# A change to a kernel

A Trainium2 kernel in raw Bass. Each change is traced through the code before it is run; then its result is given, and at the end why.

## The inputs

The reference program's inputs, by name, type and shape:

~~~text
x: float32 [32, 56, 512]
ctx_4096: float32 [32, 1500, 512]
L0_xattn_Wq: float32 [512, 512]
L0_xattn_bq: float32 [512]
L0_xattn_Wk: float32 [512, 512]
L0_xattn_bk: float32 [512]
L0_ffn_sign: float32 [512, 512]
L0_ffn_scale: float32 []
~~~

## The kernel

This version passes the check below. Parts that the changes do not touch are left out, as marked.

~~~python
from contextlib import ExitStack
import concourse.bass as bass
from concourse import mybir
F32 = mybir.dt.float32
F32R = mybir.dt.float32r
ALU = mybir.AluOpType
ACT = mybir.ActivationFunctionType
AX_X = mybir.AxisListType.X
HALF = 64
QUAD = 32
QUADS = 4
GROUPS = 3
AHEAD = 11
EARLY = 6
LOW = -1e30
def xattn_ffn_kernel(nc, x, ctx_in, Wq, bq, Wk, bk, sign, scale, out):
    B, T, D = x.shape
    S = ctx_in.shape[1]
    STEPS = B // 2
    C = D // 128
    J = D // QUAD
    KT_N = 12
    Q = S // KT_N
    KPG = KT_N // GROUPS
    GK = KPG * Q
    R = HALF + T
    SCALE = float(D) ** -0.5
    EPS = 1e-5
    MAIN = Q // 16 * 16
    REST = Q - (QUADS - 1) * QUAD
    GAPS = QUAD - REST
    assert Q * KT_N == S and 96 < Q < 128 and T <= HALF and STEPS % 2 == 0 and 6 <= AHEAD <= J
    x_v = x.rearrange("(n b) t d -> n b t d", b=2)
    out_v = out.rearrange("(n b) t d -> n b t d", b=2)
    ctx_rows = ctx_in.rearrange("b s d -> (b s) d")
    with ExitStack() as stack:
        def sb(name, shape):
            return stack.enter_context(nc.sbuf_tensor(name, shape, F32))
        def sb_r(name, shape):
            return stack.enter_context(nc.sbuf_tensor(name, shape, F32R))
        def pb(name, shape):
            return stack.enter_context(nc.psum_tensor(name, shape, F32))
        def sem(name):
            return stack.enter_context(nc.semaphore(name))
        keys = [sb(f"keys{i}", [128, 2, KT_N, D]) for i in range(2)]
        turned = sb("turned", [128, J, 2, KT_N, QUAD])
        wk = keys[1][:, 0, 0:C, :]
        wq = keys[1][:, 1, 0:C, :]
        wqk = sb("wqk", [128, C, D])
        qbias = sb("qbias", [128, C])
# ... lines 51 to 68 left out
        x_norm = sb("x_norm", [128, D])
        x_res = sb("x_res", [128, D])
        xn = sb("xn", [128, D])
        xn_turned = sb("xn_turned", [128, C, QUADS, QUAD])
        xnT = sb("xnT", [128, C, 2, T])
        crow = [sb(f"crow{i}", [128, 1]) for i in range(2)]
        qT = sb("qT", [128, QUADS, C, 2, T])
        gmax = sb("gmax", [128, QUADS])
        smax = sb("smax", [128, 1])
        cmax = sb("cmax", [128, 1])
        ebias = sb("ebias", [128, 1])
# ... lines 80 to 107 left out
        bank_b = pb("bank_b", [128, 512])
        bank_c = pb("bank_c", [128, 512])
# ... lines 110 to 115 left out
        x_norm_loaded = sem("x_norm_loaded")
# ... lines 117 to 138 left out
        turned_parts = sem("turned_parts")
        turned_ready = sem("turned_ready")
        turned_used = sem("turned_used")
        xstat_ready = sem("xstat_ready")
        xmv_ready = sem("xmv_ready")
        xvar_ready = sem("xvar_ready")
        xrstd_ready = sem("xrstd_ready")
        xn_ready = sem("xn_ready")
        xn_cleared = sem("xn_cleared")
        xn_turned_ready = sem("xn_turned_ready")
        x_spread = sem("x_spread")
        crow_ready = sem("crow_ready")
        xT_full = sem("xT_full")
        xT_copied = sem("xT_copied")
        q_full = sem("q_full")
        q_copied = sem("q_copied")
        first_q_full = sem("first_q_full")
        first_q_copied = sem("first_q_copied")
        first_q_spread_act = sem("first_q_spread_act")
        first_q_spread_dve = sem("first_q_spread_dve")
        q_spread_act = sem("q_spread_act")
        gmax_ready = sem("gmax_ready")
        smax_ready = sem("smax_ready")
        cmax_ready = sem("cmax_ready")
# ... lines 163 to 166 left out
        probsT_full = sem("probsT_full")
# ... lines 168 to 184 left out
        last_ffn_full = sem("last_ffn_full")
        last_ready = sem("last_ready")
        block = stack.enter_context(nc.Block())
        def over_steps(engine, step):
            step(0, 0, 0)
            step(1, 1, 0)
            with engine.Fori(0, STEPS // 2 - 3) as i:
                step(i * 2 + 2, 0, i + 1)
                step(i * 2 + 3, 1, i + 1)
            for p in range(STEPS - 4, STEPS):
                step(p, p % 2, p // 2)
        def is_first(p):
            return isinstance(p, int) and p == 0
        def is_second(p):
            return isinstance(p, int) and p == 1
        def is_last(p, back=0):
            return isinstance(p, int) and p >= STEPS - 1 - back
        @block.sync
        def _(sp):
            def load_keys(p, par, g, loaded=None):
                for b in range(2):
                    dst = keys[par][:, b, KPG * g:KPG * (g + 1), :].rearrange("q k d -> q (k d)")
                    at = p * (2 * S) + (b * S + g * GK)
                    if is_last(p) and b == 1 and g == GROUPS - 1:
                        src = ctx_rows[at:at + GK, :].rearrange("(q k) d -> q (k d)", k=KPG)
                        sp.dma_start(dst[0:MAIN], src[0:MAIN]).then_inc(keys_loaded[par], 16)
                        sp.dma_start(dst[MAIN:Q], src[MAIN:Q]).then_inc(keys_loaded[par], 16)
                    else:
                        src = ctx_rows[bass.ds(at, 128 * KPG), :].rearrange("(q k) d -> q (k d)", k=KPG)
                        sp.dma_start(dst, src).then_inc(loaded or keys_loaded[par], 16)
            def load_x(p, dst, loaded):
                src = x_v[bass.ds(p, 1)].rearrange("n b t d -> (n b) t d")
                for b in range(2):
                    sp.dma_start(dst[b * HALF:b * HALF + T, :], src[b]).then_inc(loaded, 16)
# ... lines 219 to 236 left out
            sp.wait_ge(acc_k_ready, C)
            sp.wait_ge(acc_q_ready, C)
            for g in range(GROUPS):
                load_keys(1, 1, g)
            def step(p, par, half):
                if not is_first(p):
                    sp.wait_ge(x1_ready, p)
                    load_x(p, x_res, x_res_loaded)
                if is_first(p):
                    sp.wait_ge(xn_ready, 2)
                    load_x(2, x_norm, x_norm_loaded)
                else:
                    sp.wait_ge(result_ready, p)
                    store(p - 1)
                if not (is_first(p) or is_last(p, 2)):
                    sp.wait_ge(xn_ready, p + 3)
                    load_x(p + 3, x_norm, x_norm_loaded)
                if not is_last(p, 1):
                    for g in range(GROUPS):
                        sp.wait_ge(attended_group, p * GROUPS + g + 1)
                        load_keys(p + 2, par, g)
                        if is_first(p) and g == 0:
                            sp.wait_ge(xn_ready, 3)
                            load_x(3, x_norm, x_norm_loaded)
            over_steps(sp, step)
            for h in range(2):
                cols = slice(h * D // 2, (h + 1) * D // 2)
                sp.wait_ge(last_ready, h + 1)
                for b in range(2):
                    sp.dma_start(out_v[STEPS - 1, b][:, cols],
# ... lines 267 to 269 left out
        def _(pool):
# ... lines 271 to 281 left out
            def x_rstd(p):
                pool.wait_ge(xmv_ready, p + 1)
                nc.gpsimd.tensor_tensor(xvar[0:R, :], xmv[0:R, 1:2], eps[0:R, :], ALU.add).then_inc(xvar_ready, 1)
                pool.wait_ge(xvar_ready, p + 1)
                nc.gpsimd.tensor_tensor(xrstd[0:R, :], xvar[0:R, :], minus_half[0:R, :],
                                        ALU.pow).then_inc(xrstd_ready, 1)
            def y_gain(p, par):
                pool.wait_ge(ymv_ready, p + 1)
                nc.gpsimd.tensor_tensor(yvar[0:R, :], ymv[0:R, 1:2], eps[0:R, :], ALU.add).then_inc(yvar_ready, 1)
                pool.wait_ge(yvar_ready, p + 1)
                nc.gpsimd.tensor_tensor(yrstd[0:R, :], yvar[0:R, :], minus_half[0:R, :],
                                        ALU.pow).then_inc(yrstd_ready, 1)
                if is_first(p):
                    pool.wait_ge(softplus_ready, 1)
                pool.wait_ge(yrstd_ready, p + 1)
                nc.gpsimd.tensor_tensor(ygain[par][0:R, :], yrstd[0:R, :], softplus[0:R, :],
                                        ALU.mult).then_inc(ygain_ready, 1)
            x_rstd(0)
            x_rstd(1)
            def step(p, par, half):
                if not is_first(p):
                    y_gain(p - 1, 1 - par)
                if not is_last(p, 1):
                    x_rstd(p + 2)
            over_steps(pool, step)
            y_gain(STEPS - 1, 1)
        @block.scalar
        def _(act):
            def copy(out_ap, in_ap):
                return nc.scalar.activation(out_ap, in_ap, ACT.Copy)
            def x_copy(p, bank):
                act.wait_ge(xT_full, p + 1)
                copy(xnT[:, :, :, :], bank[:, :].rearrange("p (c b h) -> p c b h", c=C, b=2)[
                    :, :, :, 0:T]).then_inc(xT_copied, 1)
            def x_to_quadrants(p):
                act.wait_ge(xn_turned_ready, p - 1)
                for i in range(QUADS):
                    b, t = i // 2, i % 2 * QUAD
                    n = min(QUAD, T - t)
                    for f in range(QUADS):
                        copy(xnT[QUAD * f:QUAD * (f + 1), :, b, t:t + n],
                             xn_turned[QUAD * i:QUAD * (i + 1), :, f, 0:n]).then_inc(x_spread, 1)
            def first_q_spread(yc):
                act.wait_ge(first_q_copied, yc + 1)
                for s in (1, 3):
                    for i in range(QUADS):
                        f = (i + s) % QUADS
                        copy(qT[QUAD * i:QUAD * (i + 1), s, yc, :, :],
                             qT[QUAD * f:QUAD * (f + 1), 0, yc, :, :]).then_inc(first_q_spread_act, 1)
            def q_spread_two(p):
                act.wait_ge(q_copied, p)
                for i in (0, 2):
                    f = (i + 2) % QUADS
                    copy(qT[QUAD * i:QUAD * (i + 2), 2, :, :, :],
                         qT[QUAD * f:QUAD * (f + 2), 0, :, :, :]).then_inc(q_spread_act, 1)
            def q_spread_odd(p):
                for s in (1, 3):
                    for i in range(QUADS):
                        f = (i + s) % QUADS
                        copy(qT[QUAD * i:QUAD * (i + 1), s, :, :, :],
                             qT[QUAD * f:QUAD * (f + 1), 0, :, :, :]).then_inc(q_spread_act, 1)
            def exps(p):
                act.wait_ge(ebias_ready, p + 1)
                for g in range(GROUPS):
                    nc.scalar.activation(
# ... lines 347 to 387 left out
            def step(p, par, half):
                if is_first(p):
                    x_copy(p + 1, bank_a)
                else:
                    y_to_quadrants(p - 1)
                    y_high(p - 1)
                exps(p)
                if not (is_first(p) or is_last(p)):
                    q_spread_two(p + 1)
                for g in range(GROUPS):
                    probs_copy(p, g)
                if is_first(p):
                    q_spread_two(p + 1)
                if not is_last(p):
                    q_spread_odd(p + 1)
                if not is_last(p, 1):
                    x_to_quadrants(p + 2)
            over_steps(act, step)
            for c in range(C):
                act.wait_ge(last_y_full, c + 1)
                copy(x1nT_high[:, c, :], scores[:, c, 0:R]).then_inc(last_high_ready, 1)
        @block.vector
        def _(dve):
            def turn(p, par, half, j):
                if not is_first(p):
                    dve.wait_ge(turned_used, (p - 1) * J + (j + 1))
                nc.vector.transpose(
                    turned[:, j, :, :, :].rearrange("p b k c -> p (b k) c"),
                    keys[par][:, :, :, QUAD * j:QUAD * (j + 1)].rearrange("p b k c -> p (b k) c")
                ).then_inc(turned_ready, 1)
            def turns(p, par, half, js):
                if js[0] == 0:
                    dve.wait_ge(keys_loaded[par], half * 96 + par * 96 + (16 if is_last(p) else 0))
                for j in js:
                    turn(p, par, half, j)
            def turn_thirds(g, n, j, done):
                ks = slice(KPG * g, KPG * (g + n))
                for b in range(2):
                    mm = nc.vector.transpose(turned[:, j, b, ks, :], keys[0][:, b, ks, QUAD * j:QUAD * (j + 1)])
                mm.then_inc(done, 1)
            def x_stats(p):
                dve.wait_ge(x_norm_loaded, p * 32 + 32)
                nc.vector.bn_stats(xstat[0:R, :], x_norm[0:R, :]).then_inc(xstat_ready, 1)
            def x_aggregate(p):
                nc.vector.bn_aggr(xmv[0:R, :], xstat[0:R, :]).then_inc(xmv_ready, 1)
            def x_normalise(p):
                dve.wait_ge(xrstd_ready, p + 1)
                if isinstance(p, int) and p <= 2:
                    dve.wait_ge(xT_full, p) if p else dve.wait_ge(xn_cleared, 1)
                else:
                    dve.wait_ge(xn_turned_ready, p - 2)
                nc.vector.tensor_scalar(xn[0:R, :], x_norm[0:R, :], xmv[0:R, 0:1], xrstd[0:R, :],
                                        ALU.subtract, ALU.mult).then_inc(xn_ready, 1)
            def x_turn(p):
                dve.wait_ge(xn_ready, p + 1)
                if not (isinstance(p, int) and p <= 2):
                    dve.wait_ge(x_spread, (p - 2) * (QUADS * QUADS))
                nc.vector.transpose(xn_turned[:, :, :, :].rearrange("p c f r -> p (c f) r"),
                                    xn[:, :].rearrange("p (c r) -> p c r", r=QUAD)).then_inc(xn_turned_ready, 1)
            FIRST_Q = (bank_c, attended, bank_a, bank_b)
            def first_q_add(yc):
                dve.wait_ge(first_q_full, yc + 1)
                if yc == 0:
                    dve.wait_ge(qbias_ready, 2)
                nc.vector.tensor_scalar(qT[:, 0, yc, :, :].rearrange("p b t -> p (b t)"), FIRST_Q[yc][:, 0:2 * T],
                                        qbias[:, yc:yc + 1], None, ALU.add).then_inc(first_q_copied, 1)
                dve.wait_ge(first_q_copied, yc + 1)
                for i in (0, 2):
                    f = (i + 2) % QUADS
                    nc.vector.tensor_copy(qT[QUAD * i:QUAD * (i + 2), 2, yc, :, :],
                                          qT[QUAD * f:QUAD * (f + 2), 0, yc, :, :]).then_inc(first_q_spread_dve, 1)
            def c_column(p, par, early=False):
                dve.wait_ge(xn_ready, p + 1)
                if not early:
                    dve.wait_ge(probsT_full, (p - 1) * GROUPS)
                nc.vector.tensor_tensor_reduce(out=cprod[0:R, :], in0=xn[0:R, :], in1=crep[0:R, :], scale=1.0,
                                               scalar=cconst[0:R, :], op0=ALU.mult, op1=ALU.add,
                                               accum_out=crow[par][0:R, :]).then_inc(crow_ready, 1)
            def q_add(p):
                dve.wait_ge(q_full, p)
                nc.vector.tensor_tensor(qT[:, 0, :, :, :].rearrange("p c b t -> p c (b t)"),
                                        bank_c[:, 0:C * 2 * T].rearrange("p (c n) -> p c n", c=C),
                                        qbias[:, :].rearrange("p (c o) -> p c o", o=1).to_broadcast([128, C, 2 * T]),
                                        ALU.add).then_inc(q_copied, 1)
            def softmax_bias(p, par):
                dve.wait_ge(turned_used, p * J + J)
                nc.vector.reduce_max(gmax[0:R, :], scores[0:R, :, 0:KT_N * QUAD], AX_X).then_inc(gmax_ready, 1)
                dve.wait_ge(gmax_ready, p + 1)
                nc.vector.reduce_max(smax[0:R, :], gmax[0:R, :], AX_X).then_inc(smax_ready, 1)
                dve.wait_ge(smax_ready, p + 1)
                dve.wait_ge(crow_ready, p + 1)
                nc.vector.tensor_tensor(cmax[0:R, :], smax[0:R, :], crow[par][0:R, :], ALU.add).then_inc(cmax_ready, 1)
                dve.wait_ge(cmax_ready, p + 1)
                nc.vector.tensor_tensor(ebias[0:R, :], crow[par][0:R, :], cmax[0:R, :],
                                        ALU.subtract).then_inc(ebias_ready, 1)
            def row_sums(p):
                dve.wait_ge(exp_ready, (p + 1) * GROUPS)
                nc.vector.reduce_sum(rsum[0:R, :], gsum[0:R, :], AX_X).then_inc(rsum_ready, 1)
                dve.wait_ge(rsum_ready, p + 1)
                nc.vector.reciprocal(rinv[0:R, :], rsum[0:R, :]).then_inc(rinv_ready, 1)
            def residual(p):
                dve.wait_ge(attended_group, p * GROUPS + GROUPS)
                dve.wait_ge(rinv_ready, p + 1)
                dve.wait_ge(x_res_loaded, p * 32 + 32)
                nc.vector.scalar_tensor_tensor(out=x1[0:R, :], in0=attended[0:R, :], scalar=rinv[0:R, :],
                                               in1=x_res[0:R, :], op0=ALU.mult, op1=ALU.add).then_inc(x1_ready, 1)
            def x1_stats(p):
                dve.wait_ge(x1_ready, p + 1)
                nc.vector.bn_stats(ystat[0:R, :], x1[0:R, :]).then_inc(ystat_ready, 1)
# ... lines 497 to 541 left out
            nc.vector.scalar_tensor_tensor(out=softplus[:], in0=gain, scalar=0.0, in1=glog[:],
                                           op0=ALU.max, op1=ALU.add).then_inc(softplus_ready, 1)
            dve.wait_ge(first_loaded[0], 32)
            for j in range(J):
                turn_thirds(0, 1, j, turned_parts)
            dve.wait_ge(qbias_full, 1)
            nc.vector.tensor_scalar(qbias[:], bank_b[:, 16:16 + C], SCALE, None, ALU.mult).then_inc(qbias_ready, 1)
            nc.vector.tensor_scalar(cconst[:], bank_b[:, 16 + C:17 + C], SCALE, None, ALU.mult).then_inc(qbias_ready, 1)
            dve.wait_ge(wqk_copied, C)
# ... lines 551 to 561 left out
                if j == 1:
                    for yc in range(EARLY // 2, C):
                        first_q_add(yc)
            for j in range(EARLY, J):
                turn_thirds(1, 2, j, turned_ready)
                if j == J - 4:
                    x_stats(1)
                    dve.wait_ge(xstat_ready, 2)
                if j == J - 3:
                    x_aggregate(1)
            dve.wait_ge(crep_ready, 1)
            c_column(0, 0, True)
            dve.wait_ge(crow_ready, 1)
            x_normalise(1)
            c_column(1, 1, True)
            def step(p, par, half):
                first, last = is_first(p), is_last(p)
                if not first:
                    residual(p - 1)
                    x1_stats(p - 1)
# ... lines 582 to 584 left out
                    x1_centre(p - 1)
                    x1_turn(p - 1)
                    turns(p, par, half, range(AHEAD + 1, J - 1))
                    if not is_last(p, 1):
                        x_stats(p + 2)
                        dve.wait_ge(xstat_ready, p + 3)
                    turns(p, par, half, (J - 1,))
                    if not is_last(p, 1):
                        x_aggregate(p + 2)
                    y_low(p - 1)
                softmax_bias(p, par)
                if not (first or is_last(p, 1)):
                    x_normalise(p + 2)
                    x_turn(p + 2)
                if first:
                    dve.wait_ge(signs_high_ready, C)
                    for c in range(C):
                        nc.vector.tensor_tensor(signs_low[:, c, :], signs[c][:, :], signs_high[:, c, :].bitcast(F32),
                                                ALU.subtract).then_inc(signs_split, 1)
                nxt = (p + 1, 1 - par, half + par)
                if not last:
                    q_add(p + 1)
                if not (first or last):
                    turns(*nxt, (0, 1))
                if not first:
# ... lines 610 to 612 left out
                    turns(*nxt, (0, 1, 2, 3))
                elif not last:
                    turns(*nxt, (2, 3))
                if first:
                    x_stats(2)
                    dve.wait_ge(xstat_ready, 3)
                if not last:
                    turns(*nxt, (4,))
                if first:
                    x_aggregate(2)
                if not last:
                    turns(*nxt, (5, 6))
                if first:
                    x_normalise(2)
                    x_turn(2)
                if not last:
                    turns(*nxt, (7,))
                if not is_last(p, 1):
                    c_column(p + 2, par)
                if not last:
                    turns(*nxt, range(8, AHEAD))
            over_steps(dve, step)
            p = STEPS - 1
            residual(p)
            x1_stats(p)
# ... lines 638 to 646 left out
            for h in range(2):
                cols = slice(h * D // 2, (h + 1) * D // 2)
                dve.wait_ge(last_ffn_full, h + 1)
                nc.vector.scalar_tensor_tensor(out=result[0:R, cols], in0=(bank_a, bank_c)[h][0:R, 0:D // 2],
                                               scalar=ygain[1][0:R, :], in1=x1[0:R, cols],
                                               op0=ALU.mult, op1=ALU.add).then_inc(last_ready, 1)
        @block.tensor
        def _(pe):
            def transpose_x(p, bank):
                pe.wait_ge(xn_ready, p + 1)
                for c in range(C):
                    mm = pe.transpose(bank[:, c * 128:c * 128 + R], xn[0:R, c * 128:(c + 1) * 128], ident[0:R, 0:R])
                mm.then_inc(xT_full, 1)
            def queries(p):
                if is_second(p):
                    pe.wait_ge(xT_copied, 2)
                else:
                    pe.wait_ge(x_spread, (p - 1) * (QUADS * QUADS))
                for yc in range(C):
                    for xc in range(C):
                        mm = pe.matmul(bank_c[:, yc * 2 * T:(yc + 1) * 2 * T], wqk[:, xc, yc * 128:(yc + 1) * 128],
                                       xnT[:, xc, :, :], start=(xc == 0), stop=(xc == C - 1))
                mm.then_inc(q_full, 1)
            def first_queries():
                pe.wait_ge(xT_copied, 1)
                for yc, bank in enumerate((bank_c, attended, bank_a, bank_b)):
                    if yc == C - 1:
                        pe.wait_ge(qbias_ready, 2)
                    for xc in range(C):
                        mm = pe.matmul(bank[:, 0:2 * T], wqk[:, xc, yc * 128:(yc + 1) * 128], xnT[:, xc, :, :],
                                       start=(xc == 0), stop=(xc == C - 1))
                    mm.then_inc(first_q_full, 1)
            def transpose_probs(p):
                for g in range(GROUPS):
                    bank = (bank_b[:, :], scores[:, 0, :], scores[:, 1, :])[g]
                    pe.wait_ge(exp_ready, p * GROUPS + (1 if g == 0 else GROUPS))
                    for k in range(KPG):
                        mm = pe.transpose(bank[0:Q, k * R:(k + 1) * R], probs[0:R, KPG * g + k, 0:Q], ident[0:R, 0:R])
                    mm.then_inc(probsT_full, 1)
            def attend(p, par):
# ... lines 687 to 690 left out
                for g in range(GROUPS):
# ... lines 692 to 694 left out
                    for k in range(KPG * g, KPG * (g + 1)):
                        for b in range(2):
                            mm = pe.matmul(attended[b * HALF:b * HALF + T, :], probsT[0:Q, k, b * HALF:b * HALF + T],
                                           keys[par][0:Q, b, k, :], start=(k == 0), stop=(k == KT_N - 1))
                    mm.then_inc(attended_group, 1)
            def score(p):
                if is_first(p):
                    pe.wait_ge(turned_parts, J + EARLY)
                else:
                    pe.wait_ge(q_spread_act, p * 10)
                if not is_first(p):
                    pe.wait_ge(exp_ready, p * GROUPS)
                for j in range(J):
# ... lines 708 to 711 left out
                    for i in range(QUADS):
                        n = REST if i == QUADS - 1 else QUAD
                        rows = slice(QUAD * i, QUAD * (i + 1))
                        columns = scores[:, i, 0:KT_N * QUAD].rearrange("p (k c) -> p k c", c=QUAD)
                        for b in range(2):
                            mm = pe.matmul(columns[b * HALF:b * HALF + T, :, 0:n],
                                           qT[rows, (j - i) % QUADS, j // QUADS, b, :],
                                           turned[rows, j, b, :, 0:n], start=(j == 0), stop=(j == J - 1))
                    mm.then_inc(turned_used, 1)
            def feed_forward(p):
                pe.wait_ge(y_high_ready, p + 1)
                if is_first(p):
                    pe.wait_ge(signs_split, C)
                for c in range(C):
                    pe.matmul(bank_a[0:R, :], x1nT_high[:, c, :], signs_high[:, c, :], start=(c == 0), stop=False)
                    pe.matmul(bank_a[0:R, :], x1nT_high[:, c, :], signs_low[:, c, :], start=False, stop=False)
                pe.wait_ge(y_low_ready, p + 1)
                for c in range(C):
                    mm = pe.matmul(bank_a[0:R, :], x1nT_low[:, c, :], signs_high[:, c, :], start=False,
                                   stop=(c == C - 1))
                mm.then_inc(ffn_full, 1)
# ... lines 733 to 760 left out
            def step(p, par, half):
                first, last = is_first(p), is_last(p)
                score(p)
                if first:
                    transpose_x(1, bank_a)
                if not last:
                    queries(p + 1)
                if not first:
                    feed_forward(p - 1)
                transpose_probs(p)
                attend(p, par)
            over_steps(pe, step)
            p = STEPS - 1
            keep_warm(bank_b, 9, ident)
            pe.wait_ge(x1n_ready, p + 1)
# ... lines 776 to 790 left out
_INS = ["x", "ctx_4096", "L0_xattn_Wq", "L0_xattn_bq", "L0_xattn_Wk", "L0_xattn_bk", "L0_ffn_sign", "L0_ffn_scale"]
def kernel(**inputs):
# ... lines 793 to 798 left out
    for name in _INS:
# ... lines 800 to 803 left out
        args.append(nc.dram_tensor(f"in_{name}", a.shape, _mybir.dt.from_np(a.dtype), kind="ExternalInput").ap())
    args.append(nc.dram_tensor("out_0", inputs["x"].shape, _mybir.dt.from_np(_np.dtype("float32")),
# ... lines 806 to 810 left out
~~~

## The check

Each version is built for the chip and then run in the instruction-level simulator with its race detector on. The run must end, and the outputs must be finite and agree with the reference within bounds. A version can fail by a data race, a semaphore race, a deadlock, NaN or inf, wrong values, a read of memory that it has not written, or a refusal by the build. The simulator fills memory that was never written with NaN and refuses most reads of bytes that still belong to an earlier tile.

## Change 1, to the kernel above

~~~diff
--- before.py
+++ after.py
@@ -10,6 +10,8 @@
 QUAD = 32
 QUADS = 4
 GROUPS = 3
+SLOTS = 12
+RING = 4
 AHEAD = 11
 EARLY = 6
 LOW = -1e30
@@ -29,7 +31,7 @@
     MAIN = Q // 16 * 16
     REST = Q - (QUADS - 1) * QUAD
     GAPS = QUAD - REST
-    assert Q * KT_N == S and 96 < Q < 128 and T <= HALF and STEPS % 2 == 0 and 6 <= AHEAD <= J
+    assert Q * KT_N == S and 96 < Q < 128 and T <= HALF and STEPS % 2 == 0 and 6 <= AHEAD <= SLOTS < J
     x_v = x.rearrange("(n b) t d -> n b t d", b=2)
     out_v = out.rearrange("(n b) t d -> n b t d", b=2)
     ctx_rows = ctx_in.rearrange("b s d -> (b s) d")
@@ -43,7 +45,7 @@
         def sem(name):
             return stack.enter_context(nc.semaphore(name))
         keys = [sb(f"keys{i}", [128, 2, KT_N, D]) for i in range(2)]
-        turned = sb("turned", [128, J, 2, KT_N, QUAD])
+        turned = sb("turned", [128, SLOTS, 2, KT_N, QUAD])
         wk = keys[1][:, 0, 0:C, :]
         wq = keys[1][:, 1, 0:C, :]
         wqk = sb("wqk", [128, C, D])
@@ -70,9 +72,10 @@
         x_res = sb("x_res", [128, D])
         xn = sb("xn", [128, D])
         xn_turned = sb("xn_turned", [128, C, QUADS, QUAD])
-        xnT = sb("xnT", [128, C, 2, T])
-        crow = [sb(f"crow{i}", [128, 1]) for i in range(2)]
-        qT = sb("qT", [128, QUADS, C, 2, T])
+        xnT = sb("xnT", [128, RING, C, 2, T])
+        queries_of = sb("queries_of", [128, RING, C, 2, T])
+        crow = [sb(f"crow{i}", [128, 1]) for i in range(RING)]
+        qT = sb("qT", [128, QUADS - 1, C, 2, T])
         gmax = sb("gmax", [128, QUADS])
         smax = sb("smax", [128, 1])
         cmax = sb("cmax", [128, 1])
@@ -185,20 +188,22 @@
         last_ffn_full = sem("last_ffn_full")
         last_ready = sem("last_ready")
         block = stack.enter_context(nc.Block())
-        def over_steps(engine, step):
-            step(0, 0, 0)
-            step(1, 1, 0)
-            with engine.Fori(0, STEPS // 2 - 3) as i:
-                step(i * 2 + 2, 0, i + 1)
-                step(i * 2 + 3, 1, i + 1)
-            for p in range(STEPS - 4, STEPS):
-                step(p, p % 2, p // 2)
+        def place(u):
+            return (u + 1) % RING
+        PE_X = (0, 1, 3, 5)
+        TURNED_X = [u for u in range(2, STEPS) if u not in PE_X]
+        def pe_x_count(u):
+            return PE_X.index(u) + 1
+        def turned_x_count(u):
+            return TURNED_X.index(u) + 1
+        def q_count(p):
+            return p + 1 if p < 2 else p + 2
         def is_first(p):
-            return isinstance(p, int) and p == 0
-        def is_second(p):
-            return isinstance(p, int) and p == 1
+            return p == 0
         def is_last(p, back=0):
-            return isinstance(p, int) and p >= STEPS - 1 - back
+            return p >= STEPS - 1 - back
+        def x_of(p):
+            return ([2], [3, 4], [5, 6])[p] if p < 3 else [p + 4] if p < STEPS - 4 else []
         @block.sync
         def _(sp):
             def load_keys(p, par, g, loaded=None):
@@ -238,27 +243,28 @@
             sp.wait_ge(acc_q_ready, C)
             for g in range(GROUPS):
                 load_keys(1, 1, g)
+            def next_x(u):
+                sp.wait_ge(xn_ready, u)
+                load_x(u, x_norm, x_norm_loaded)
             def step(p, par, half):
                 if not is_first(p):
                     sp.wait_ge(x1_ready, p)
                     load_x(p, x_res, x_res_loaded)
-                if is_first(p):
-                    sp.wait_ge(xn_ready, 2)
-                    load_x(2, x_norm, x_norm_loaded)
-                else:
+                if p < 3:
+                    next_x(2 * p + 2)
+                if not is_first(p):
                     sp.wait_ge(result_ready, p)
                     store(p - 1)
-                if not (is_first(p) or is_last(p, 2)):
-                    sp.wait_ge(xn_ready, p + 3)
-                    load_x(p + 3, x_norm, x_norm_loaded)
+                if 3 <= p < STEPS - 5:
+                    next_x(p + 5)
                 if not is_last(p, 1):
                     for g in range(GROUPS):
                         sp.wait_ge(attended_group, p * GROUPS + g + 1)
                         load_keys(p + 2, par, g)
-                        if is_first(p) and g == 0:
-                            sp.wait_ge(xn_ready, 3)
-                            load_x(3, x_norm, x_norm_loaded)
-            over_steps(sp, step)
+                        if p < 3 and g == (0 if is_first(p) else 1):
+                            next_x(2 * p + 3)
+            for p in range(STEPS):
+                step(p, p % 2, p // 2)
             for h in range(2):
                 cols = slice(h * D // 2, (h + 1) * D // 2)
                 sp.wait_ge(last_ready, h + 1)
@@ -301,45 +307,46 @@
             def step(p, par, half):
                 if not is_first(p):
                     y_gain(p - 1, 1 - par)
-                if not is_last(p, 1):
-                    x_rstd(p + 2)
-            over_steps(pool, step)
+                for u in x_of(p):
+                    x_rstd(u)
+            for p in range(STEPS):
+                step(p, p % 2, p // 2)
             y_gain(STEPS - 1, 1)
         @block.scalar
         def _(act):
             def copy(out_ap, in_ap):
                 return nc.scalar.activation(out_ap, in_ap, ACT.Copy)
-            def x_copy(p, bank):
-                act.wait_ge(xT_full, p + 1)
-                copy(xnT[:, :, :, :], bank[:, :].rearrange("p (c b h) -> p c b h", c=C, b=2)[
+            def x_copy(u, bank):
+                act.wait_ge(xT_full, pe_x_count(u))
+                copy(xnT[:, place(u), :, :, :], bank[:, :].rearrange("p (c b h) -> p c b h", c=C, b=2)[
                     :, :, :, 0:T]).then_inc(xT_copied, 1)
-            def x_to_quadrants(p):
-                act.wait_ge(xn_turned_ready, p - 1)
+            def x_to_quadrants(u):
+                act.wait_ge(xn_turned_ready, turned_x_count(u))
                 for i in range(QUADS):
                     b, t = i // 2, i % 2 * QUAD
                     n = min(QUAD, T - t)
                     for f in range(QUADS):
-                        copy(xnT[QUAD * f:QUAD * (f + 1), :, b, t:t + n],
+                        copy(xnT[QUAD * f:QUAD * (f + 1), place(u), :, b, t:t + n],
                              xn_turned[QUAD * i:QUAD * (i + 1), :, f, 0:n]).then_inc(x_spread, 1)
             def first_q_spread(yc):
                 act.wait_ge(first_q_copied, yc + 1)
                 for s in (1, 3):
                     for i in range(QUADS):
                         f = (i + s) % QUADS
-                        copy(qT[QUAD * i:QUAD * (i + 1), s, yc, :, :],
-                             qT[QUAD * f:QUAD * (f + 1), 0, yc, :, :]).then_inc(first_q_spread_act, 1)
-            def q_spread_two(p):
-                act.wait_ge(q_copied, p)
+                        copy(qT[QUAD * i:QUAD * (i + 1), s - 1, yc, :, :],
+                             queries_of[QUAD * f:QUAD * (f + 1), place(0), yc, :, :]).then_inc(first_q_spread_act, 1)
+            def q_spread_two(u):
+                act.wait_ge(q_copied, q_count(u - 1))
                 for i in (0, 2):
                     f = (i + 2) % QUADS
-                    copy(qT[QUAD * i:QUAD * (i + 2), 2, :, :, :],
-                         qT[QUAD * f:QUAD * (f + 2), 0, :, :, :]).then_inc(q_spread_act, 1)
-            def q_spread_odd(p):
+                    copy(qT[QUAD * i:QUAD * (i + 2), 1, :, :, :],
+                         queries_of[QUAD * f:QUAD * (f + 2), place(u), :, :, :]).then_inc(q_spread_act, 1)
+            def q_spread_odd(u):
                 for s in (1, 3):
                     for i in range(QUADS):
                         f = (i + s) % QUADS
-                        copy(qT[QUAD * i:QUAD * (i + 1), s, :, :, :],
-                             qT[QUAD * f:QUAD * (f + 1), 0, :, :, :]).then_inc(q_spread_act, 1)
+                        copy(qT[QUAD * i:QUAD * (i + 1), s - 1, :, :, :],
+                             queries_of[QUAD * f:QUAD * (f + 1), place(u), :, :, :]).then_inc(q_spread_act, 1)
             def exps(p):
                 act.wait_ge(ebias_ready, p + 1)
                 for g in range(GROUPS):
@@ -398,21 +405,26 @@
                     probs_copy(p, g)
                 if is_first(p):
                     q_spread_two(p + 1)
+                if p in (1, 2):
+                    x_copy(2 * p + 1, bank_c)
                 if not is_last(p):
                     q_spread_odd(p + 1)
-                if not is_last(p, 1):
-                    x_to_quadrants(p + 2)
-            over_steps(act, step)
+                if x_of(p):
+                    x_to_quadrants(x_of(p)[-1])
+            for p in range(STEPS):
+                step(p, p % 2, p // 2)
             for c in range(C):
                 act.wait_ge(last_y_full, c + 1)
                 copy(x1nT_high[:, c, :], scores[:, c, 0:R]).then_inc(last_high_ready, 1)
         @block.vector
         def _(dve):
             def turn(p, par, half, j):
-                if not is_first(p):
-                    dve.wait_ge(turned_used, (p - 1) * J + (j + 1))
+                if j >= SLOTS:
+                    dve.wait_ge(turned_used, p * J + j - SLOTS + 1)
+                elif not is_first(p):
+                    dve.wait_ge(turned_used, (p - 1) * J + (j + SLOTS if j < J - SLOTS else j) + 1)
                 nc.vector.transpose(
-                    turned[:, j, :, :, :].rearrange("p b k c -> p (b k) c"),
+                    turned[:, j % SLOTS, :, :, :].rearrange("p b k c -> p (b k) c"),
                     keys[par][:, :, :, QUAD * j:QUAD * (j + 1)].rearrange("p b k c -> p (b k) c")
                 ).then_inc(turned_ready, 1)
             def turns(p, par, half, js):
@@ -430,18 +442,22 @@
                 nc.vector.bn_stats(xstat[0:R, :], x_norm[0:R, :]).then_inc(xstat_ready, 1)
             def x_aggregate(p):
                 nc.vector.bn_aggr(xmv[0:R, :], xstat[0:R, :]).then_inc(xmv_ready, 1)
-            def x_normalise(p):
-                dve.wait_ge(xrstd_ready, p + 1)
-                if isinstance(p, int) and p <= 2:
-                    dve.wait_ge(xT_full, p) if p else dve.wait_ge(xn_cleared, 1)
+            def x_normalise(u):
+                dve.wait_ge(xrstd_ready, u + 1)
+                if is_first(u):
+                    dve.wait_ge(xn_cleared, 1)
+                elif u - 1 in PE_X:
+                    dve.wait_ge(xT_full, pe_x_count(u - 1))
                 else:
-                    dve.wait_ge(xn_turned_ready, p - 2)
+                    dve.wait_ge(xn_turned_ready, turned_x_count(u - 1))
+                if not is_first(u):
+                    dve.wait_ge(crow_ready, u)
                 nc.vector.tensor_scalar(xn[0:R, :], x_norm[0:R, :], xmv[0:R, 0:1], xrstd[0:R, :],
                                         ALU.subtract, ALU.mult).then_inc(xn_ready, 1)
-            def x_turn(p):
-                dve.wait_ge(xn_ready, p + 1)
-                if not (isinstance(p, int) and p <= 2):
-                    dve.wait_ge(x_spread, (p - 2) * (QUADS * QUADS))
+            def x_turn(u):
+                dve.wait_ge(xn_ready, u + 1)
+                if turned_x_count(u) > 1:
+                    dve.wait_ge(x_spread, (turned_x_count(u) - 1) * (QUADS * QUADS))
                 nc.vector.transpose(xn_turned[:, :, :, :].rearrange("p c f r -> p (c f) r"),
                                     xn[:, :].rearrange("p (c r) -> p c r", r=QUAD)).then_inc(xn_turned_ready, 1)
             FIRST_Q = (bank_c, attended, bank_a, bank_b)
@@ -449,26 +465,27 @@
                 dve.wait_ge(first_q_full, yc + 1)
                 if yc == 0:
                     dve.wait_ge(qbias_ready, 2)
-                nc.vector.tensor_scalar(qT[:, 0, yc, :, :].rearrange("p b t -> p (b t)"), FIRST_Q[yc][:, 0:2 * T],
+                nc.vector.tensor_scalar(queries_of[:, place(0), yc, :, :].rearrange("p b t -> p (b t)"), FIRST_Q[yc][:, 0:2 * T],
                                         qbias[:, yc:yc + 1], None, ALU.add).then_inc(first_q_copied, 1)
                 dve.wait_ge(first_q_copied, yc + 1)
                 for i in (0, 2):
                     f = (i + 2) % QUADS
-                    nc.vector.tensor_copy(qT[QUAD * i:QUAD * (i + 2), 2, yc, :, :],
-                                          qT[QUAD * f:QUAD * (f + 2), 0, yc, :, :]).then_inc(first_q_spread_dve, 1)
-            def c_column(p, par, early=False):
-                dve.wait_ge(xn_ready, p + 1)
-                if not early:
-                    dve.wait_ge(probsT_full, (p - 1) * GROUPS)
+                    nc.vector.tensor_copy(qT[QUAD * i:QUAD * (i + 2), 1, yc, :, :],
+                                          queries_of[QUAD * f:QUAD * (f + 2), place(0), yc, :, :]).then_inc(first_q_spread_dve, 1)
+            def c_column(u, p=None):
+                dve.wait_ge(xn_ready, u + 1)
+                if p is not None:
+                    dve.wait_ge(probsT_full, (p + 1) * GROUPS)
                 nc.vector.tensor_tensor_reduce(out=cprod[0:R, :], in0=xn[0:R, :], in1=crep[0:R, :], scale=1.0,
                                                scalar=cconst[0:R, :], op0=ALU.mult, op1=ALU.add,
-                                               accum_out=crow[par][0:R, :]).then_inc(crow_ready, 1)
-            def q_add(p):
-                dve.wait_ge(q_full, p)
-                nc.vector.tensor_tensor(qT[:, 0, :, :, :].rearrange("p c b t -> p c (b t)"),
-                                        bank_c[:, 0:C * 2 * T].rearrange("p (c n) -> p c n", c=C),
-                                        qbias[:, :].rearrange("p (c o) -> p c o", o=1).to_broadcast([128, C, 2 * T]),
-                                        ALU.add).then_inc(q_copied, 1)
+                                               accum_out=crow[u % RING][0:R, :]).then_inc(crow_ready, 1)
+            def q_add(full, bank, u, n, y0, y1):
+                dve.wait_ge(q_full, full)
+                nc.vector.tensor_tensor(
+                    queries_of[:, place(u):place(u) + n, y0:y1, :, :].rearrange("p n c b t -> p c n (b t)"),
+                    bank[:, 0:(y1 - y0) * n * 2 * T].rearrange("p (c n m) -> p c n m", n=n, m=2 * T),
+                    qbias[:, y0:y1].rearrange("p (c n o) -> p c n o", n=1, o=1).to_broadcast([128, y1 - y0, n, 2 * T]),
+                    ALU.add).then_inc(q_copied, 1)
             def softmax_bias(p, par):
                 dve.wait_ge(turned_used, p * J + J)
                 nc.vector.reduce_max(gmax[0:R, :], scores[0:R, :, 0:KT_N * QUAD], AX_X).then_inc(gmax_ready, 1)
@@ -476,9 +493,9 @@
                 nc.vector.reduce_max(smax[0:R, :], gmax[0:R, :], AX_X).then_inc(smax_ready, 1)
                 dve.wait_ge(smax_ready, p + 1)
                 dve.wait_ge(crow_ready, p + 1)
-                nc.vector.tensor_tensor(cmax[0:R, :], smax[0:R, :], crow[par][0:R, :], ALU.add).then_inc(cmax_ready, 1)
+                nc.vector.tensor_tensor(cmax[0:R, :], smax[0:R, :], crow[p % RING][0:R, :], ALU.add).then_inc(cmax_ready, 1)
                 dve.wait_ge(cmax_ready, p + 1)
-                nc.vector.tensor_tensor(ebias[0:R, :], crow[par][0:R, :], cmax[0:R, :],
+                nc.vector.tensor_tensor(ebias[0:R, :], crow[p % RING][0:R, :], cmax[0:R, :],
                                         ALU.subtract).then_inc(ebias_ready, 1)
             def row_sums(p):
                 dve.wait_ge(exp_ready, (p + 1) * GROUPS)
@@ -542,7 +559,7 @@
             nc.vector.scalar_tensor_tensor(out=softplus[:], in0=gain, scalar=0.0, in1=glog[:],
                                            op0=ALU.max, op1=ALU.add).then_inc(softplus_ready, 1)
             dve.wait_ge(first_loaded[0], 32)
-            for j in range(J):
+            for j in range(SLOTS):
                 turn_thirds(0, 1, j, turned_parts)
             dve.wait_ge(qbias_full, 1)
             nc.vector.tensor_scalar(qbias[:], bank_b[:, 16:16 + C], SCALE, None, ALU.mult).then_inc(qbias_ready, 1)
@@ -562,20 +579,20 @@
                 if j == 1:
                     for yc in range(EARLY // 2, C):
                         first_q_add(yc)
-            for j in range(EARLY, J):
+            for j in range(EARLY, SLOTS):
                 turn_thirds(1, 2, j, turned_ready)
-                if j == J - 4:
-                    x_stats(1)
-                    dve.wait_ge(xstat_ready, 2)
-                if j == J - 3:
-                    x_aggregate(1)
+            x_stats(1)
+            dve.wait_ge(xstat_ready, 2)
+            turn(0, 0, 0, SLOTS)
+            x_aggregate(1)
+            for j in range(SLOTS + 1, J):
+                turn(0, 0, 0, j)
             dve.wait_ge(crep_ready, 1)
-            c_column(0, 0, True)
-            dve.wait_ge(crow_ready, 1)
+            c_column(0)
             x_normalise(1)
-            c_column(1, 1, True)
+            c_column(1)
             def step(p, par, half):
-                first, last = is_first(p), is_last(p)
+                first, last, ahead = is_first(p), is_last(p), x_of(p)
                 if not first:
                     residual(p - 1)
                     x1_stats(p - 1)
@@ -585,25 +602,33 @@
                     x1_centre(p - 1)
                     x1_turn(p - 1)
                     turns(p, par, half, range(AHEAD + 1, J - 1))
-                    if not is_last(p, 1):
-                        x_stats(p + 2)
-                        dve.wait_ge(xstat_ready, p + 3)
+                    if ahead:
+                        x_stats(ahead[0])
+                        dve.wait_ge(xstat_ready, ahead[0] + 1)
                     turns(p, par, half, (J - 1,))
-                    if not is_last(p, 1):
-                        x_aggregate(p + 2)
+                    if ahead:
+                        x_aggregate(ahead[0])
                     y_low(p - 1)
                 softmax_bias(p, par)
-                if not (first or is_last(p, 1)):
-                    x_normalise(p + 2)
-                    x_turn(p + 2)
+                if ahead and not first:
+                    x_normalise(ahead[0])
+                    if len(ahead) == 1:
+                        x_turn(ahead[0])
                 if first:
                     dve.wait_ge(signs_high_ready, C)
                     for c in range(C):
                         nc.vector.tensor_tensor(signs_low[:, c, :], signs[c][:, :], signs_high[:, c, :].bitcast(F32),
                                                 ALU.subtract).then_inc(signs_split, 1)
                 nxt = (p + 1, 1 - par, half + par)
-                if not last:
-                    q_add(p + 1)
+                if p < 2:
+                    q_add(q_count(p), bank_c, p + 1, 1, 0, C)
+                elif p == 2:
+                    q_add(q_count(p) - 1, bank_c, 3, 2, 0, C // 2)
+                    q_add(q_count(p), bank_b, 3, 2, C // 2, C)
+                elif not last:
+                    u = p + p % 2 + 1
+                    half_c = (1 - p % 2) * C // 2
+                    q_add(q_count(p), bank_c, u, min(2, STEPS - u), half_c, half_c + C // 2)
                 if not (first or last):
                     turns(*nxt, (0, 1))
                 if not first:
@@ -613,25 +638,29 @@
                     turns(*nxt, (0, 1, 2, 3))
                 elif not last:
                     turns(*nxt, (2, 3))
-                if first:
-                    x_stats(2)
-                    dve.wait_ge(xstat_ready, 3)
+                x_late = 2 if first else ahead[1] if len(ahead) > 1 else None
+                if x_late:
+                    x_stats(x_late)
+                    dve.wait_ge(xstat_ready, x_late + 1)
                 if not last:
                     turns(*nxt, (4,))
-                if first:
-                    x_aggregate(2)
+                if x_late:
+                    x_aggregate(x_late)
+                if len(ahead) > 1:
+                    c_column(ahead[0], p)
                 if not last:
                     turns(*nxt, (5, 6))
-                if first:
-                    x_normalise(2)
-                    x_turn(2)
+                if x_late:
+                    x_normalise(x_late)
+                    x_turn(x_late)
                 if not last:
                     turns(*nxt, (7,))
-                if not is_last(p, 1):
-                    c_column(p + 2, par)
+                if ahead:
+                    c_column(ahead[-1], p)
                 if not last:
                     turns(*nxt, range(8, AHEAD))
-            over_steps(dve, step)
+            for p in range(STEPS):
+                step(p, p % 2, p // 2)
             p = STEPS - 1
             residual(p)
             x1_stats(p)
@@ -652,20 +681,22 @@
                                                op0=ALU.mult, op1=ALU.add).then_inc(last_ready, 1)
         @block.tensor
         def _(pe):
-            def transpose_x(p, bank):
-                pe.wait_ge(xn_ready, p + 1)
+            def transpose_x(u, bank):
+                pe.wait_ge(xn_ready, u + 1)
                 for c in range(C):
                     mm = pe.transpose(bank[:, c * 128:c * 128 + R], xn[0:R, c * 128:(c + 1) * 128], ident[0:R, 0:R])
                 mm.then_inc(xT_full, 1)
-            def queries(p):
-                if is_second(p):
-                    pe.wait_ge(xT_copied, 2)
-                else:
-                    pe.wait_ge(x_spread, (p - 1) * (QUADS * QUADS))
-                for yc in range(C):
+            def queries(bank, u, n, y0, y1):
+                for v in range(u, u + n):
+                    if v in PE_X:
+                        pe.wait_ge(xT_copied, pe_x_count(v))
+                    else:
+                        pe.wait_ge(x_spread, turned_x_count(v) * (QUADS * QUADS))
+                for yc in range(y0, y1):
                     for xc in range(C):
-                        mm = pe.matmul(bank_c[:, yc * 2 * T:(yc + 1) * 2 * T], wqk[:, xc, yc * 128:(yc + 1) * 128],
-                                       xnT[:, xc, :, :], start=(xc == 0), stop=(xc == C - 1))
+                        mm = pe.matmul(bank[:, (yc - y0) * n * 2 * T:(yc - y0 + 1) * n * 2 * T],
+                                       wqk[:, xc, yc * 128:(yc + 1) * 128], xnT[:, place(u):place(u) + n, xc, :, :],
+                                       start=(xc == 0), stop=(xc == C - 1))
                 mm.then_inc(q_full, 1)
             def first_queries():
                 pe.wait_ge(xT_copied, 1)
@@ -673,8 +704,8 @@
                     if yc == C - 1:
                         pe.wait_ge(qbias_ready, 2)
                     for xc in range(C):
-                        mm = pe.matmul(bank[:, 0:2 * T], wqk[:, xc, yc * 128:(yc + 1) * 128], xnT[:, xc, :, :],
-                                       start=(xc == 0), stop=(xc == C - 1))
+                        mm = pe.matmul(bank[:, 0:2 * T], wqk[:, xc, yc * 128:(yc + 1) * 128],
+                                       xnT[:, place(0), xc, :, :], start=(xc == 0), stop=(xc == C - 1))
                     mm.then_inc(first_q_full, 1)
             def transpose_probs(p):
                 for g in range(GROUPS):
@@ -699,7 +730,7 @@
                     mm.then_inc(attended_group, 1)
             def score(p):
                 if is_first(p):
-                    pe.wait_ge(turned_parts, J + EARLY)
+                    pe.wait_ge(turned_parts, SLOTS + EARLY)
                 else:
                     pe.wait_ge(q_spread_act, p * 10)
                 if not is_first(p):
@@ -714,9 +745,12 @@
                         rows = slice(QUAD * i, QUAD * (i + 1))
                         columns = scores[:, i, 0:KT_N * QUAD].rearrange("p (k c) -> p k c", c=QUAD)
                         for b in range(2):
-                            mm = pe.matmul(columns[b * HALF:b * HALF + T, :, 0:n],
-                                           qT[rows, (j - i) % QUADS, j // QUADS, b, :],
-                                           turned[rows, j, b, :, 0:n], start=(j == 0), stop=(j == J - 1))
+                            if j % QUADS == i:
+                                q = queries_of[rows, place(p), j // QUADS, b, :]
+                            else:
+                                q = qT[rows, (j - i) % QUADS - 1, j // QUADS, b, :]
+                            mm = pe.matmul(columns[b * HALF:b * HALF + T, :, 0:n], q,
+                                           turned[rows, j % SLOTS, b, :, 0:n], start=(j == 0), stop=(j == J - 1))
                     mm.then_inc(turned_used, 1)
             def feed_forward(p):
                 pe.wait_ge(y_high_ready, p + 1)
@@ -763,13 +797,24 @@
                 score(p)
                 if first:
                     transpose_x(1, bank_a)
-                if not last:
-                    queries(p + 1)
+                if p < 2:
+                    queries(bank_c, p + 1, 1, 0, C)
+                elif p == 2:
+                    queries(bank_c, 3, 2, 0, C // 2)
+                    queries(bank_b, 3, 2, C // 2, C)
+                elif not last:
+                    u = p + p % 2 + 1
+                    half_c = (1 - p % 2) * C // 2
+                    queries(bank_c, u, min(2, STEPS - u), half_c, half_c + C // 2)
                 if not first:
                     feed_forward(p - 1)
+                if p in (1, 2):
+                    pe.wait_ge(q_copied, q_count(p))
+                    transpose_x(2 * p + 1, bank_c)
                 transpose_probs(p)
                 attend(p, par)
-            over_steps(pe, step)
+            for p in range(STEPS):
+                step(p, p % 2, p // 2)
             p = STEPS - 1
             keep_warm(bank_b, 9, ident)
             pe.wait_ge(x1n_ready, p + 1)
~~~

### Trace

1. The hunks, in order.
   - Constants and assert: `SLOTS = 12`, `RING = 4`, `6 <= AHEAD <= SLOTS < J`.
   - Buffers: `turned` has 12 slots instead of J. `xnT` has 4 places, `queries_of` is new with 4 places, `crow` has 4 entries, `qT` has 3 shifts.
   - `over_steps` and `is_second` go; `place`, `PE_X`, `TURNED_X`, count helpers and `x_of` come in. All steps are unrolled.
   - sync: `next_x` reschedules loads of `x_norm`.
   - gpsimd: `x_rstd` over `x_of(p)`.
   - scalar: `x_copy`, `x_to_quadrants` and the q spreads get new places and counts; `x_copy(2 * p + 1, bank_c)` is added at steps 1 and 2.
   - vector: slot waits in `turn`, new waits in `x_normalise` and `x_turn`, `c_column(u, p)`, `q_add` with bank and halves, a new prologue, and late x work.
   - tensor: paired `queries`, `bank_b` at p == 2, `transpose_x` into `bank_c`, slot index in `score`.

2. Sizes. `FIRST_Q` has four banks indexed by yc, so C = 4, D = 512, J = 16. `turned` loses 4·2·12·32·4 = 12288 bytes. `xnT` gains 96T, `queries_of` 128T, and `qT` loses 32T, so the gain is 192T, at most 12288 at T = 64. Two `crow` columns add 8 bytes. Growth is negligible.

3. Slots. Does `turn(p, 12)` overwrite slot 0 early? It waits `p * J + j - SLOTS + 1` = 16p+1, the completion of `score(p)` j=0. `turn(p, 0)` waits (p-1)·16+13, the previous user j=12 of slot 0. `turn(p, 5)` waits (p-1)·16+6. Each count names the last reader, so no slot is overwritten early.

4. Does the ring deadlock? At step p the vector queue reaches j=12..14 after `x1_turn(p - 1)`. It needs `score(p)` j=0..2, which needs `q_spread_act` 10p and `exp_ready` 3p, both from step p-1 on the scalar queue. `score(p)` stands before `feed_forward(p - 1)` on the tensor queue. No cycle.

5. Prologue. `turned_parts` gets 12 in the first printed loop, and the score waits `SLOTS + EARLY` = 18, so the left-out loop must supply 6, as it did for J + EARLY. `turned_ready` gets 6 from j=6..11 and 4 from `turn` at 12..15, which keeps the sum at 16 if the left-out early loop gives 6. `turn(0,0,0,12)` waits `turned_used` 1, which `score(0)` gives before it needs turn 13. The exact waits inside `score` and the early loop are partly left out.

6. x schedule. `x_of`: [2], [3,4], [5,6], then p+4 while p < STEPS-4. Loads: step 0 gives 2 and 3, step 1 gives 4 and 5, step 2 gives 6 and 7, step p from 3 gives p+5 up to STEPS-1. Each waits `xn_ready` u, so `x_normalise(u-1)` has finished with `x_norm`. At step 1, SP blocks on xn_ready 4; `x_normalise(3)` uses load 3 from step 0 and needs nothing later from SP. At step 2, load 6 waits `xn_ready` 6, given by `x_normalise(5)` from load 5 at step 1.

7. Can `x_normalise` overwrite `xn` too soon? u=4 waits `xT_full` 3 (x 0, 1, 3) and `crow_ready` 4. u=5 waits `xn_turned_ready` 2 (x 2, 4) and `crow_ready` 5. u=7 waits `xn_turned_ready` 3. The crow increments come in u order 0,1,2,...; all readers of `xn` are covered. `xrstd` for u=4 is written only after `xmv_ready` 5, whose aggregate follows `x_normalise(3)`.

8. Does `c_column(3, 1)` wait in a circle? It needs `probsT_full` 6. Before `transpose_probs(1)` the tensor queue waits `q_copied` 2 and `xn_ready` 4, both issued earlier by the vector queue at step 1, and `feed_forward(0)` uses y values from that step's start. `exps(1)` follows `ebias_ready` 2, also already issued. It closes. At step 2 the same line needs `q_copied` 4 and `xn_ready` 6, also earlier.

9. Places in `xnT`. u = 3,4 take 0,1; 5,6 take 2,3; 7,8 take 0,1; the pairs are adjacent. x7 is written to place 0 on the scalar queue at step 3, after `exps(3)`, which follows `score(3)`, after `queries` for 3,4 at step 2. x9 goes to place 2 at step 5; its old pair 5,6 was read at steps 3 and 4. Waits: v=3 needs `xT_copied` 3, v=4 `x_spread` 32, v=5 `xT_copied` 4, v=6 `x_spread` 48. These match the emitted counts.

10. Queries. p=3: u=5, halves 0:2; p=4: u=5, halves 2:4; p=5: u=7. With STEPS even, p=STEPS-3 and STEPS-2 give u=STEPS-1 and n=1. `q_full` and `q_copied` are 1, 2, then 3 and 4 at p=2, then 5 at p=3: `q_count` gives 1, 2, 4, 5. `q_spread_two(5)` waits `q_copied` 6, both halves. `q_spread_two(6)` waits 7, more than needed, yet `q_add` at step 5 only needs `queries` after `score(5)`.

11. Overwriting `queries_of`. At p=3 places 2,3 held u=1,2; `q_add` follows `softmax_bias(3)`, which waits for all of `score(3)`, hence after `score(2)` and spread 2. At p=5 places 0,1 held 3,4, and score(4) is done. `qT` for p+1 is written after `q_copied` `q_count(p)`, given after `score(p)`.

12. PSUM banks. `bank_b` at p=2: the last reader is `probs_copy(1, 0)`, before `q_spread_odd(2)` on the scalar queue, and `score(2)` waits `q_spread_act` 20. `transpose_probs(2)` writes `bank_b` only after `q_copied` 4, so `q_add` has read it. `transpose_x(3, bank_c)` follows `q_copied` 2; the next `bank_c` write at step 2 waits `xT_copied` 3. At step 3 it waits `xT_copied` 4. The Trainium skill's PSUM page warns that a first matmul clears the written bits of the whole bank; the groups here run one after another, so none loses a partial sum.

13. Legality. `q_add` operands have three free dims (c, n, 2T), one input in PSUM. The Trainium skill's page on DVE scalar operands describes the tensor-tensor layout as three 3-D patterns, and partitions are counted apart. The output spans (yc-y0)·n·2T up to 8T ≤ 512 fp32, one bank; each matmul has at most 256 columns. The order n, b, t is the same in the moving operand, bank and `queries_of`.

14. Score index. Shift 0 reads `queries_of[rows, place(p)]`, shifts 1..3 read `qT[... - 1]`, written at `s - 1` for s = 1, 3 and at index 1 for s = 2. First step: `first_q_add` writes `place(0)` = 1, spreads read it. Consistent.

15. `crow`: `c_column(p + 4)` writes entry p%4 after `softmax_bias(p)` read it. At p=2, u=5,6 write entries 1 and 2, both used. `cprod` still waits for `probsT_full` of the current step.

16. Weighing. No fault appears in the printed lines. The riskiest new access is `queries(bank_b, 3, 2, C // 2, C)` beside `transpose_probs(2)`; `pe.wait_ge(q_copied, q_count(p))` closes it. What remains is a left-out line that still counts `turned_parts` by J or indexes `turned` beyond slot 11. The forecast is a pass.

Verdict before the run: it passes the check (chance of passing: 84 in 100).

### Result

The version passed the check. It also gave the right result on a Trainium2 chip.

## Why change 1 passed

A near version failed with a data race:

~~~text
RaceCondition: Single-core race (core 0)
WRITE(xn) without proper synchronization with prior op READ(xn) which is DVE instruction #159, but this WRITE is only synchronized with DVE instructions through #158.
Prior Instruction I-1696 : DVE TENSOR_TENSOR_REDUCE wait:S[probsT_full]>=6 out=[dt.float32@probs_set:[[1536, 120], [1, 512]], dt.float32@crow3_set:[[1, 120], [1, 1]]] in=[dt.float32@xn_set:[[512, 120], [1, 512]], dt.float32@crep_set:[[512, 120], [1, 512]], dt.float32@cconst_set:[[1, 120], [1, 1]], 1] isa_opcode=174 verify=True op_name=TENSOR_TENSOR_REDUCE rd1_en=True subdim=0 shape=CustomDveShape.TTSS imm2=0.0 row=1 perf_max=0 stateful=False 
[cut]
~~~

From that version to this one:

~~~diff
--- before.py
+++ after.py
@@ -451,4 +451,6 @@
                 else:
                     dve.wait_ge(xn_turned_ready, turned_x_count(u - 1))
+                if not is_first(u):
+                    dve.wait_ge(crow_ready, u)
                 nc.vector.tensor_scalar(xn[0:R, :], x_norm[0:R, :], xmv[0:R, 0:1], xrstd[0:R, :],
                                         ALU.subtract, ALU.mult).then_inc(xn_ready, 1)
@@ -588,5 +590,4 @@
             dve.wait_ge(crep_ready, 1)
             c_column(0)
-            dve.wait_ge(crow_ready, 1)
             x_normalise(1)
             c_column(1)
~~~

Step 1 is the first with two x tiles: `x_of(1)` is [3, 4]. The vector queue issues `c_column(3, 1)`, which reads `xn`, then `turns(*nxt, (5, 6))`, then `x_normalise(4)`, which rewrites `xn`. The line that keeps this right is `dve.wait_ge(crow_ready, u)`. With u = 4 it needs four increments, from `c_column` of 0, 1, 2 and 3, so that read has finished.

The near version lacks this wait in `x_normalise`. Its message names the read: a TENSOR_TENSOR_REDUCE with `S[probsT_full]>=6` and output `crow3_set`. That is `c_column(3, 1)`, since (1 + 1) · 3 = 6 and 3 % 4 = 3. The writer is cut off, but is likely `x_normalise(4)`. Its `xrstd_ready` 5 goes back to `x_aggregate(4)`, issued just before the column, which fits "only synchronized with DVE instructions through #158" against a read at #159. `xT_full` 3 covers only the tensor engine's read.

In the kernel before the change, `c_column(p + 2, par)` was separated from the next `x_normalise` by `softmax_bias`, whose waits on later vector increments covered the read.

The rule comes from the message: issue order on the vector queue does not order this write after that read. The near version on a chip is not run.

The trace in hindsight. The forecast was right. Step 7 decided it: `xT_full` 3 and `crow_ready` 4 before `x_normalise(4)`. Recounted, `xT_full` 3 covers x 0, 1 and 3, and the crow order is 0, 1, 2, 3, 4. Step 8 rightly shows that `probsT_full` 6 makes no circle. Step 16 puts the main risk on `bank_b`, while the near version's run shows the `xn` rewrite broke first.

Step 5 rests on the left-out early loop for its 6, and step 12 on the unseen body of `probs_copy` for the last reader of `bank_b`. The pass settles both doubts for the simulator, and the chip run gave the right result.

To carry over. When a raw Bass change puts a second tile through one buffer within a step, check that the rewrite waits, directly or through another engine that has itself waited, on a semaphore raised by every earlier reader or, for a compute reader, by a later compute instruction or an explicit drain on that reader's engine (for a reader on the rewriting engine an explicit drain alone serves too), including readers on the same vector queue; a wait reached only through an instruction issued before the reader does not cover it.
